# A change to a kernel

A Trainium2 kernel in raw Bass. Each change is traced through the code before it is run; then its result is given, and at the end why.

## The inputs

From the reference program:

~~~python
kernel_name = 'mk_vit_tower_d1_tok_img512_r4_0ab9c4'
~~~

The reference program's inputs, by name, type and shape:

~~~text
x: float32 [128, 3, 224, 224]
L0_tok_W: float32 [128, 2352]
L0_tok_b: float32 [128]
L0_tok_class_token: float32 [1, 128]
L0_tok_pos_embed: float32 [65, 128]
L0_attn_W_c: float32 [256, 128]
L0_ffn_ln_in_g: float32 [128]
L0_ffn_ln_in_b: float32 [128]
L0_ffn_router_w: float32 [128, 16]
L0_ffn_router_b: float32 [16]
L0_ffn_ew1: float32 [16, 128, 512]
L0_ffn_eb1: float32 [16, 512]
L0_ffn_ew2: float32 [16, 512, 128]
L0_ffn_eb2: float32 [16, 128]
L0_ffn_sw1: float32 [128, 256]
L0_ffn_sb1: float32 [256]
L0_ffn_sw2: float32 [256, 128]
L0_ffn_sb2: float32 [128]
L0_ffn_ff_ln_g: float32 [128]
L0_ffn_ff_ln_b: float32 [128]
L0_ffn_ff_w1: float32 [128, 512]
L0_ffn_ff_b1: float32 [512]
L0_ffn_ff_w2: float32 [512, 128]
L0_ffn_ff_b2: float32 [128]
~~~

## The kernel

This version passes the check below. Parts that the changes do not touch are left out, as marked.

~~~python
from contextlib import ExitStack
import numpy as np
import concourse.bass as bass
from concourse import mybir
F32 = mybir.dt.float32
F32R = mybir.dt.float32r
BF16 = mybir.dt.bfloat16
U32 = mybir.dt.uint32
I32 = mybir.dt.int32
ALU = mybir.AluOpType
ACT = mybir.ActivationFunctionType
AX = mybir.AxisListType
P = 128
D = 128
BATCH, CH, IMG, PATCH = 128, 3, 224, 28
# ... lines 16 to 20 left out
GT = 4
GTOK = GT * P
GIMG = GTOK // SEQ
GROUPS = PATCH_TILES // GT
TOKENS = TILES * P
E, DH, DS = 16, 512, 256
EC, SC = DH // P, DS // P
# ... lines 28 to 35 left out
SPARE_TILES = EXPERT_TILES - TOKENS * TOPK // EROWS
ZROWS = E * CAP + SPARE_TILES * EROWS
MAIN = 21
BLOCKS = ((0, 32), (32, 64), (64, KROWS))
EXTRA = PATCH - MAIN
W_TILES = -(-MAIN // 4)
FOURTH = 96
DVE_GAPS = [(0, 0), (0, 2), (0, 4), (1, 4), (1, 6), (1, 0), (1, 2)]
POOL_GAPS = [(0, 1), (0, 3), (0, 5), (0, 6), (0, 7), (1, 3), (1, 5), (1, 7), (1, 1)]
assert MAIN == len(BLOCKS) * EXTRA and MAIN % 4 == 1
QUADS = MAIN // 4
# ... lines 47 to 53 stand in the diff
V_SB1 = V_EB2 + E
# ... lines 55 to 62 stand in the diff
    row = np.arange(P) % SEQ
    c[:, C_MASK:C_MASK + SEQ] = np.arange(SEQ)[None] < row[:, None]
    c[:, C_MASK + SEQ - 1] = 1
    c[:, C_CLS] = row == SEQ - 1
    c[:, C_KEEP] = row != SEQ - 1
    c[:, C_IOTA:C_IOTA + E] = np.arange(E)
    c[:, C_PREF:C_PREF + P] = np.arange(P)[:, None] < np.arange(P)[None]
    c[:, C_BASE:C_BASE + E] = np.arange(E) * CAP
    c[:, C_TILE] = np.arange(P)
    return c
def build(nc, consts, x, tok_w, tok_b, cls_tok, pos, w_c, ln_g, ln_b, r_w, r_b, ew1, eb1, ew2, eb2,
          sw1, sb1, sw2, sb2, f_g, f_b, fw1, fb1, fw2, fb2, out):
    with ExitStack() as ctx:
        def sb(name, shape, dt=F32):
            return ctx.enter_context(nc.sbuf_tensor(name, shape, dt))
        def sem(name):
            return ctx.enter_context(nc.semaphore(name))
        def dram(name, shape, dt=F32):
            return nc.dram_tensor(name, shape, dt, kind="Internal").ap()
        z_rows = dram("z_rows", [ZROWS, D])
        y_rows = dram("y_rows", [EXPERT_TILES * EROWS, D])
        r_dram = dram("r_dram", [P, TILES, D])
# ... lines 85 to 93 left out
        cols = sb("cols", [P, V_END])
        sb2q = sb("sb2q", [P, 1])
        pos_t = sb("pos_t", [P, D])
        wp = sb("wp", [P, MAIN, D])
        wc = sb("wc", [P, 2, D])
        rw = sb("rw", [P, E])
        rb = sb("rb", [P, E])
        hcls = sb("hcls", [P, D])
        vcls = sb("vcls", [P, D])
# ... lines 103 to 105 left out
        XCOLS = GIMG * NP * IMG
        XZ = XCOLS // 4
        region = sb("region", [P, 2 * XCOLS])
        xb = [region[:, u * XCOLS:(u + 1) * XCOLS] for u in range(2)]
        wnat = region[:, XCOLS:XCOLS + CH * PATCH * PATCH].rearrange("h (c y x) -> h c y x", c=CH, y=PATCH)
        wlaid = region[:, XCOLS + CH * PATCH * PATCH:XCOLS + CH * PATCH * PATCH + P * MAIN]\
            .rearrange("h (r s) -> h r s", s=MAIN)
# ... lines 113 to 120 left out
        zin = [carve(EH * D).rearrange("p (h d) -> p h d", h=EH) for _ in range(4)]
        h2T = [carve(EROWS) for _ in range(2)]
        ehT = [carve(EC * EROWS).rearrange("p (c r) -> p c r", c=EC) for _ in range(2)]
        yout = [carve(EH * D).rearrange("p (h d) -> p h d", h=EH) for _ in range(2)]
        sw1_t = carve(DS)
        sw2_t = carve(SC * D).rearrange("p (c d) -> p c d", c=SC)
        fw1_t = carve(DH)
        fw2_t = carve(EC * D).rearrange("p (c d) -> p c d", c=EC)
        gat = [carve(GT * TOPK * D).rearrange("p (t k d) -> p t k d", t=GT, k=TOPK) for _ in range(2)]
        shs = carve(SC * GTOK).rearrange("p (c r) -> p c r", c=SC)
        shF = carve(GTOK)
        moe = carve(GT * D).rearrange("p (t d) -> p t d", t=GT)
        z4 = carve(GT * D).rearrange("p (t d) -> p t d", t=GT)
        h4T = carve(GTOK)
        ffs = carve(EC * GTOK).rearrange("p (c r) -> p c r", c=EC)
        oF = carve(GTOK)
        ht3 = [carve(GTOK) for _ in range(2)]
        r_res = carve(TILES * D)
# ... lines 139 to 141 left out
        xf = sb("xf", [P, QUADS * 4 * HTOK])
        xquad = [xf[:, u * 4 * HTOK:(u + 1) * 4 * HTOK].rearrange("p (q t j) -> p q t j", q=2, j=2) for u in range(QUADS)]
        xlast = sb("xlast", [P, HTOK])
        eb2_rows = xf[:, 0:E * D]
        wparts = sb("wparts", [P, 2 * DH + 2 * DS], F32R)
        h4h, h4l, hth, htl = (parts[:, i * GTOK:(i + 1) * GTOK] for i in range(4))
        fw1h, fw1l = (wparts[:, i * DH:(i + 1) * DH] for i in range(2))
        sw1h, sw1l = (wparts[:, 2 * DH + i * DS:2 * DH + (i + 1) * DS] for i in range(2))
        def tm(name):
            return sb(name, [P, GT, D])
        h = [tm(f"h{u}") for u in range(2)]
# ... lines 153 to 159 stand in the diff
        shift = xs[:, :, :].rearrange("p i s -> p (i s)")[:, 0:TILES * TOPK]
        s_t = sb("s_t", [P, GT, SEQ])
        a_bd = tm("a_bd")
        h2 = tm("h2")
        z = [tm(f"z{u}") for u in range(2)]
        rr = tm("rr")
        hT = sb("hT", [P, GTOK])
        pos0, xcls, xclsT = (rr[:, t] for t in range(3))
        vecs = rr[0:V_END, 3]
        st = sb("st", [P, GT, 6])
        mv = sb("mv", [P, GT, 2])
# ... lines 171 to 198 left out
        dsh = sb("dsh", [P, E])
        one_e = sb("one_e", [P, E])
        cum = sb("cum", [P, E])
        cmp = sb("cmp", [P, E])
        ejt = sb("ejt", [P, 2])
        tj = sb("tj", [P, 1])
        ejc = sb("ejc", [1, EXPERT_TILES], I32)
        rowj = sb("rowj", [1, EXPERT_TILES], I32)
        tail = sb("tail", [1, E], I32)
        zeros = sb("zeros", [P, EH * D])
        zsrc = zeros[:, :].rearrange("p (h d) -> p h d", h=EH)
# ... lines 210 to 219 stand in the diff
        memset_done, neghalf_set, dve_setup = sem("memset_done"), sem("neghalf_set"), sem("dve_setup")
        cls_var, cls_rstd, xcls_ready = sem("cls_var"), sem("cls_rstd"), sem("xcls_ready")
# ... lines 222 to 231 stand in the diff
        c_done, cT_ready, w_done, th_ready = sem("c_done"), sem("cT_ready"), sem("w_done"), sem("th_ready")
        t4_done, var2_ready, rstd2_ready, z_ready = sem("t4_done"), sem("var2_ready"), sem("rstd2_ready"), sem("z_ready")
        r_ready, t5_done, hT_ready, l_done = sem("r_ready"), sem("t5_done"), sem("hT_ready"), sem("l_done")
        rs_ready = sem("rs_ready")
        gate_ready, gexp_ready, m2_ready, p_done, pos_ready = (
            sem("gate_ready"), sem("gexp_ready"), sem("m2_ready"), sem("p_done"), sem("pos_ready"))
        dve_step = sem("dve_step")
        r_free, hT_free = sem("r_free"), sem("hT_free")
        z_free = [sem(f"z_free{u}") for u in range(2)]
        tab_step, tab_ready, spare_zeroed, tails_zeroed = sem("tab_step"), sem("tab_ready"), sem("spare_zeroed"), sem("tails_zeroed")
        tail_ready, past_ready, shift_ready, ejt_ready, tej_done = (
# ... lines 243 to 264 left out
        A_STEPS, R_STEPS = 7, 16
        FF_BANK = (0, 5, 1, 2)
        DVE_STEPS, DVE_STEPS3 = A_STEPS + R_STEPS, 3
        def bc(ap, shape):
            return ap.to_broadcast(shape)
        def groups(eng, first, last, body):
            assert (last - first) % 2 == 0
            with eng.Fori(0, (last - first) // 2) as i:
                for j in range(first, first + 2):
                    body(i * 2 + j, j % 2, i + j // 2)
        def one(body, g):
            body(g, g % 2, g // 2)
        def plain(eng):
            eng.sem_inc(wait_carried, 1)
        def col(n):
            return cols[:, n:n + 1]
        def half(k, u):
            return xb[k].rearrange("p (u t x) -> p u t x", u=HALVES, x=PATCH)[:, u]
        def block_parts(k, u, n):
            lo, hi = BLOCKS[n]
# ... lines 285 to 293 stand in the diff
            eng.wait_ge(tail_ready, 1)
            with eng.Fori(0, E // 8) as e:
                rows = [eng.value_load(tail[0:1, bass.ds(e * 4 + (first + n), 1)], min_val=0, max_val=ZROWS - EROWS)
                        for n in range(4)]
                for row in rows:
                    eng.dma_start(z_rows[bass.ds(row, EROWS)].rearrange("(h p) d -> p h d", p=P), zsrc)\
                       .then_inc(tails_zeroed, 16)
        block = ctx.enter_context(nc.Block())
        @block.sync
        def _(sp):
# ... lines 304 to 310 stand in the diff
                    for c in range(CH):
                        src = x[bass.ds(g * GIMG + b, 1), c].rearrange("o (n y) w -> y (o n) w", y=PATCH)
                        sp.dma_start(dst[c:KROWS:CH], src).then_inc(x_loaded[k][u], 16)
            def reload_x(g, k, u):
                sp.wait_ge(xact_ready, units_before(g - 2, u + 1))
                load_x(g, k, u)
            def stores(r, k, h, nt=GT):
                tile = r * GT - GT if nt == GT else PATCH_TILES
                sp.wait_ge(hT_ready, r + 1)
                sp.dma_start(ht_dram[:, bass.ds(tile, nt)],
# ... lines 321 to 363 left out
            sp.wait_ge(xunit_used, units_before(GROUPS, 0))
# ... lines 365 to 383 left out
            with sp.Fori(1, 1 + GROUPS) as i:
                for n in range(4):
                    expert_loads(i * 4 + n, 4 + n)
                sp.dma_start(r_res[:, bass.ds(i * GTOK - GTOK, GTOK)].rearrange("p (t d) -> p t d", t=GT),
                             r_dram[:, bass.ds(i * GT - GT, GT)]).then_inc(r_loaded, 16)
            sp.dma_start(r_res[:, PATCH_TILES * D:], r_dram[:, PATCH_TILES]).then_inc(r_loaded, 16)
# ... lines 390 to 396 left out
            def store_out(q, nt=GT):
                sp.wait_ge(out_ready, q + 2)
                res = r_res.rearrange("p (t d) -> p t d", d=D)
# ... lines 400 to 413 left out
            store_out(GROUPS - 5)
            load_ht(GROUPS, 0, (GROUPS - 5) * 6 + 12, 1)
            for q in range(GROUPS - 4, GROUPS):
                store_out(q)
            store_out(GROUPS, 1)
            sp.wait_ge(out_stored, 16 * TILES)
        @block.scalar
        def _(act):
            loads = [(vecs[V_EB1:V_EB2], eb1.rearrange("e (c p) -> (e c) p", p=P)),
                     (vecs[V_EB2:V_SB1], eb2), (vecs[V_SB1:V_SB2], sb1.rearrange("(c p) -> c p", p=P)),
# ... lines 424 to 430 stand in the diff
                     (rb[:, :], r_b.partition_broadcast(P))]
# ... lines 432 to 439 stand in the diff
                n = min(4, MAIN - 4 * b)
                act.wait_ge(wp_t, b + 1)
                act.activation(wp[:, 4 * b:4 * b + n].rearrange("p x h -> p (x h)"), bank[b][:, 0:n * P], ACT.Copy)\
                   .then_inc(wp_ready, 1)
            act.wait_ge(setup_t, 1)
            act.activation(cols[:, :], bank[7][:, 0:V_END], ACT.Copy).then_inc(cols_ready, 1)
            act.wait_ge(setup_t, 2)
            act.activation(xclsT, bank[7][:, P:2 * P], ACT.Copy).then_inc(xclsT_ready, 1)
            act.activation(xs[:, :, SEQ - 1], bank[7][:, P:P + GIMG], ACT.Copy)
            act.wait_ge(cols_ready, 1)
            def copy_units(g, k, lo, hi):
                for n in range(lo, hi):
                    u, i = divmod(n, UNITS)
                    for j in range(len(BLOCKS)):
                        if 4 * i <= j * EXTRA < 4 * i + 4:
                            act.wait_ge(block_moved, g * (HALVES * len(BLOCKS)) + (u * len(BLOCKS) + j + 1))
                    if n >= UNITS or not (isinstance(g, int) and g == 0):
                        act.wait_ge(xunit_used, units_before(g, u - 1) + (i + 1))
                    src = half(k, u)
                    if i < QUADS:
                        ins = act.activation(xquad[i].rearrange("p q t j -> p t q j"),
                                             src[:, :, 4 * i:4 * i + 4].rearrange("p t (q j) -> p t q j", j=2), ACT.Copy)
# ... lines 462 to 470 stand in the diff
                act.activation(xs[:, :, 0:SEQ - 1], t2[:, :].rearrange("p (i s) -> p i s", s=SEQ)[:, :, 0:SEQ - 1],
                               ACT.Copy).then_inc(xT_ready, 1)
            def take_z(g, k, h, nt=GT):
                if not (isinstance(g, int) and g == 0):
                    act.wait_ge(hT_free, g * 16)
                act.wait_ge(t5_done, g + 1)
                act.activation(hT[:, 0:nt * P], t5[:, 0:nt * P], ACT.Identity, scale=col(V_LG), bias=col(V_LB))\
                   .then_inc(hT_ready, 1)
            def take_r(g, k, h, nt=GT):
                if not (isinstance(g, int) and g == 0):
                    act.wait_ge(r_free, g * 16)
                act.wait_ge(rs_ready, g + 1)
                for t in range(nt):
                    ins = act.activation(rr[:, t], h2[:, t], ACT.Identity, scale=rs1[:, t:t + 1], bias=rs2[:, t:t + 1])
# ... lines 485 to 491 left out
            def take_a(g):
                act.wait_ge(t3_done, g + 1)
                act.activation(aT[:, :], t3[:, :], ACT.Copy).then_inc(aT_ready, 1)
            def take_c(g):
                act.wait_ge(c_done, g + 1)
                act.activation(cT[:, :], c_ps[:, :], ACT.Copy).then_inc(cT_ready, 1)
            def take_w(g, nt=GT):
                act.wait_ge(w_done, g + 1)
                act.activation(th[:, 0:nt * P], w_ps[:, 0:nt * P], ACT.Tanh, scale=0.5).then_inc(th_ready, 1)
            def body(g, k, h, ahead=2, nt=GT):
                def high(lo, hi):
                    if ahead:
                        copy_units(g + 1, 1 - k, lo, hi)
                def high_next(lo, hi):
                    if ahead > 1:
                        copy_units(g + 2, k, lo, hi)
                high(4, 5)
                take_x(g)
                high(5, 7)
                take_s(g)
                high(7, 9)
                take_a(g)
                high(9, 10)
                take_c(g)
                high(10, 12)
# ... lines 517 to 532 stand in the diff
            body(GROUPS - 2, 0, GROUPS // 2 - 1, ahead=1)
            body(GROUPS - 1, 1, GROUPS // 2 - 1, ahead=0)
            one(take_z, GROUPS)
            one(take_r, GROUPS)
            route_b(GROUPS)
            zero_tails(act, E // 2)
            def take_in(j, n):
                act.wait_ge(h2l_ready, j - 1) if n > 1 else None
                act.wait_ge(tin_done, j + 1)
                act.activation(h2T[n % 2], bank[0][:, 0:EROWS], ACT.Identity, scale=col(V_LG), bias=col(V_LB))\
                   .then_inc(h2T_ready, 1)
            def silus(j, n, ahead=True):
                ex = act.value_load(ejc[0:1, bass.ds(j, 1)], min_val=0, max_val=E - 1)
                bias = [cols[:, bass.ds(ex * EC + c, 1)] for c in range(EC)]
                for c in range(EC):
                    if c == 2 and ahead:
                        take_in(j + 1, n + 1)
                    act.wait_ge(up_done, j * EC + c + 1)
                    act.activation(ehT[n % 2][:, c], bank[1 + c][:, 0:EROWS], ACT.Silu, bias=bias[c])\
# ... lines 552 to 563 left out
            for j in range(EXPERT_TILES - 4, EXPERT_TILES):
                silus(j, j, ahead=j + 1 < EXPERT_TILES)
            def silu3(n, b, dst, bias, w):
                act.wait_ge(u_done, n + 1)
                act.activation(dst[:, 0:w], bank[b][:, 0:w], ACT.Silu, bias=bias).then_inc(u_used, 1)
            def sh_silu(q, n, nt=GT):
                for c in range(SC):
                    silu3(n + c, (4 + c) % 3, shs[:, c], col(V_SB1 + c), nt * P)
            def sh_out(q, nt=GT):
                act.wait_ge(shd_done, q + 1)
                act.activation(shF[:, 0:nt * P], bank[3][:, 0:nt * P], ACT.Identity, scale=SHARED, bias=sb2q[:, 0:1])\
                   .then_inc(shF_ready, 1)
            def z_in(q, nt=GT):
                act.wait_ge(tz_done, q + 1)
                act.activation(h4T[:, 0:nt * P], bank[5][:, 0:nt * P], ACT.Identity, scale=col(V_FG), bias=col(V_FB))
                act.activation(h4h[:, 0:nt * P], bank[5][:, 0:nt * P], ACT.Identity, scale=col(V_FG), bias=col(V_FB))\
                   .then_inc(h4T_ready, 1)
            def ff_silu(q, n, nt=GT):
                for c in range(EC):
                    silu3(n + c, FF_BANK[c], ffs[:, c], col(V_FB1 + c), nt * P)
            def ff_out(q, nt=GT):
                act.wait_ge(ffd_done, q + 1)
                act.activation(oF[:, 0:nt * P], bank[4][:, 0:nt * P], ACT.Identity, bias=col(V_FB2)).then_inc(oF_ready, 1)
# ... lines 587 to 606 left out
                if sh3:
                    sh_silu(q + 3, n + 4, sh3)
            groups(act, 0, GROUPS - 4, step3)
            one(step3, GROUPS - 4)
            step3(GROUPS - 3, 1, GROUPS // 2 - 2, sh3=1)
            last = (GROUPS - 3) * 6 + 12
            step3(GROUPS - 2, 0, GROUPS // 2 - 1, sh3=0, sh2=1, n=last)
            step3(GROUPS - 1, 1, GROUPS // 2 - 1, sh3=0, sh2=0, z1=1, n=last + EC)
            step3(GROUPS, 0, GROUPS // 2, sh3=0, sh2=0, z1=0, now=1, n=last + 2 * EC)
        @block.gpsimd
        def _(pool):
# ... lines 618 to 627 stand in the diff
            pool.wait_ge(memset_done, 1)
            for u in range(2):
                at = E * CAP + u * EROWS
                pool.dma_start(z_rows[at:at + EROWS].rearrange("(h p) d -> p h d", p=P), zsrc).then_inc(z_free[u], 16)
            rstd(cls_var, 1, rstd1[:, 0:1], var1[:, 0:1], cls_rstd)
            def scatter(r, k, nt=GT):
                pool.wait_ge(z_ready, r + 1)
                pool.wait_ge(pos_ready, r + 1)
                plain(pool)
                for t in range(nt):
                    for s in range(TOPK):
# ... lines 639 to 655 left out
            pool.tensor_tensor(past, past, bc(dsh[:, :].unsqueeze(1), [P, TILES * TOPK, E]), ALU.mult)\
# ... lines 657 to 669 left out
            def gather(q, k, s, nt=GT, lo=0):
                if lo == 0:
                    if s == 0:
                        pool.wait_ge(idx_ready, q + 1)
                    if not (isinstance(q, int) and q < 2):
                        pool.wait_ge((mix0_done, mix_done)[s], q - 1)
                    plain(pool)
                for t in range(lo, nt):
# ... lines 678 to 695 left out
            gather(2, 0, 0)
            step3(0, 0, 0)
            groups(pool, 1, GROUPS - 3, step3)
            step3(GROUPS - 3, 1, GROUPS // 2 - 2, a=1)
            step3(GROUPS - 2, 0, GROUPS // 2 - 1, b=1, a=0)
            step3(GROUPS - 1, 1, GROUPS // 2 - 1, b=0, a=0)
        @block.vector
        def _(dve):
            def move_block(g, k, h, u, n):
                if n == 0:
                    dve.wait_ge(x_loaded[k][u], h * (16 * HIMG * CH) + 16 * HIMG * CH)
# ... lines 707 to 713 stand in the diff
            dve.memset(zeros[:, :], 0.0)
            dve.memset(one_e[:, :], 1.0)
            for buf in (var1, var2):
                dve.memset(buf[:, :], 1.0)
            dve.memset(rstd2[:, :], 1.0).then_inc(memset_done, 1)
            dve.wait_ge(pads_zeroed, 1)
            dve.wait_ge(ld_w, 16)
            dve.tensor_copy(wlaid[:, 0:KROWS:CH], wnat[:, 0, :, 0:MAIN]).then_inc(w_laid, 1)
            for j, (lo, hi) in enumerate(BLOCKS):
                for c in range(CH):
                    first = lo + (c - lo) % CH
                    rows = len(range(first, hi, CH))
                    y = (first - c) // CH
# ... lines 727 to 740 stand in the diff
            def link(ins):
                n[0] += 1
                ins.then_inc(dve_setup, 1)
            def settle():
                dve.wait_ge(dve_setup, n[0])
            link(dve.tensor_copy(pref[:, :], cst[:, C_PREF:C_PREF + P]))
            link(dve.tensor_copy(base[:, :], cst[:, C_BASE:C_BASE + E]))
            link(dve.tensor_tensor(hcls[:, :], hcls[:, :], pos0, ALU.mult))
            settle()
            link(dve.bn_stats(st[:, 0], hcls[:, :]))
            settle()
# ... lines 752 to 755 left out
            dve.tensor_scalar(xcls, hcls[:, :], mv[:, 0, 0:1], rstd1[:, 0:1], ALU.subtract, ALU.mult)\
               .then_inc(xcls_ready, 1)
            dve.wait_ge(xcls_ready, 1)
            link(dve.tensor_scalar(vcls[:, :], xcls, cst[:, C_CLS:C_CLS + 1], None, ALU.mult))
            dve.wait_ge(cols_ready, 1)
            dve.tensor_scalar(sb2q[:, :], col(V_SB2), SHARED, None, ALU.mult).then_inc(sb2q_ready, 1)
# ... lines 762 to 770 left out
            def normalise(dst, src, mv, scale, nt):
                for t in range(nt):
                    ins = dve.tensor_scalar(dst[:, t], src[:, t], mv[:, t, 0:1], scale[:, t:t + 1],
                                            ALU.subtract, ALU.mult)
                return ins
            mask3 = bc(mask.unsqueeze(1), [P, GT, SEQ])
            def attend_norm(g, k, link, settle):
                dve.wait_ge(h_ready, g + 1)
                stats(lambda t: h[k][:, t], GT, st, mv, link, settle)
                dve.tensor_scalar(var1[:, :], mv[:, :, 1], EPS, None, ALU.add).then_inc(var1_ready, 1)
            def body(r, k, h_, nt=GT, attn=True, ahead=2):
                m = [0]
                nk = nt * TOPK
                slot = r * nk - nk if nt == GT else PATCH_TILES * TOPK
                def link(ins):
                    m[0] += 1
                    ins.then_inc(dve_step, 1)
                    return m[0]
                def settle(n):
                    dve.wait_ge(dve_step, r * DVE_STEPS + n)
                def move(n):
                    if ahead:
                        move_block(r + 1, 1 - k, h_ + k, 1, n)
                def move_next(n):
# ... lines 795 to 803 stand in the diff
                    dve.wait_ge(rstd1_ready, r + 1)
                    normalise(xh, h[k], mv, rstd1, GT).then_inc(xh_ready, 1)
                dve.wait_ge(t4_done, r + 1)
                if not (isinstance(r, int) and r == 0):
                    dve.wait_ge(r_ready, r)
                src = h[1 - k][:, 0:nt] if nt == GT else hcls[:, :].unsqueeze(1)
                settle(link(dve.scalar_tensor_tensor(out=h2[:, 0:nt], in0=t4[:, 0:nt], scalar=0.5, in1=src,
                                                     op0=ALU.mult, op1=ALU.add)))
                stats(lambda t: h2[:, t], nt, st2, mv2, link, settle)
                dve.tensor_scalar(var2[:, 0:nt], mv2[:, 0:nt, 1], EPS, None, ALU.add)
                dve.tensor_scalar(var2[:, GT:GT + nt], mv2[:, 0:nt, 1], 1.0 + EPS, EPS * EPS, ALU.mult, ALU.add)\
                   .then_inc(var2_ready, 1)
                move(1)
                if attn:
                    dve.wait_ge(s_done, r + 1)
                    for i in range(2):
                        q = slice(i * SEQ, (i + 1) * SEQ)
                        ins = dve.tensor_tensor(s_t[q], s_ps[q, :, q], mask3[q], ALU.mult)
                    settle(link(ins))
                    settle(link(dve.tensor_reduce(mx[:, :], s_t[:, :, :], AX.X, ALU.max)))
                    dve.tensor_tensor(s_t[:, :, :], s_t[:, :, :], bc(mx[:, :].unsqueeze(2), [P, GT, SEQ]),
                                      ALU.subtract).then_inc(smax_ready, 1)
                move(2)
                if attn:
                    dve.wait_ge(xh_ready, r + 1)
                    dve.scalar_tensor_tensor(out=vp[:, :, :], in0=xh[:, :, :], scalar=cst[:, C_KEEP:C_KEEP + 1],
                                             in1=bc(vcls[:, :].unsqueeze(1), [P, GT, D]), op0=ALU.mult,
# ... lines 831 to 833 left out
                    link(dve.tensor_tensor(s_t[:, :, :], s_t[:, :, :], mask3, ALU.mult))
                    settle(link(dve.reciprocal(rsm[:, :], sm[:, :])))
                    for i in range(2):
                        q = slice(i * SEQ, (i + 1) * SEQ)
                        ins = dve.tensor_tensor(a_bd[q, :, q], s_t[q], bc(rsm[q, :].unsqueeze(2), [SEQ, GT, SEQ]), ALU.mult)
# ... lines 839 to 843 left out
                settle(link(dve.tensor_tensor(rs2[:, 0:nt], mv2[:, 0:nt, 0], rstd2[:, 0:nt], ALU.mult)))
                dve.tensor_scalar(rs2[:, 0:nt], rs2[:, 0:nt], -1.0, 0.5, ALU.mult, ALU.add).then_inc(rs_ready, 1)
# ... lines 846 to 848 left out
                settle(link(dve.tensor_tensor(lg[:, 0:nt], l_ps[:, 0:nt], bc(rb[:, :].unsqueeze(1), [P, nt, E]), ALU.add)))
# ... lines 850 to 858 left out
                dve.tensor_tensor(d18[:, 0:nt, 0:E], lg[:, 0:nt], bc(top, [P, nt, E]), ALU.subtract)
                dve.tensor_tensor(d18[:, 0:nt, E:E + TOPK], m8[:, 0:nt, 0:TOPK], bc(top, [P, nt, TOPK]),
# ... lines 861 to 863 left out
                settle(link(dve.tensor_tensor(oh[:, 0:nk], bc(iota.unsqueeze(1), [P, nk, E]),
                                              bc(i2[:, 0:nk].unsqueeze(2), [P, nk, E]), ALU.is_equal)))
# ... lines 866 to 871 left out
                base4 = bc(base[:, :].unsqueeze(1), [P, nt, E])
# ... lines 873 to 880 left out
                pp_step = link(dve.tensor_tensor(pk, pk, oh[:, 0:nk], ALU.mult))
                settle(gsm_step)
                w_out = w_all[:, bass.ds(slot, nk)].rearrange("p (t k) -> p t k", k=TOPK)
                dve.tensor_tensor(w_out, d18[:, 0:nt, E:E + TOPK], bc(rgsm[:, 0:nt].unsqueeze(2), [P, nt, TOPK]), ALU.mult)
# ... lines 885 to 895 left out
            body(GROUPS - 2, 0, GROUPS // 2 - 1, ahead=1)
            body(GROUPS - 1, 1, GROUPS // 2 - 1, ahead=0)
            body(GROUPS, 0, GROUPS // 2, attn=False, ahead=0)
            dve.wait_ge(dve_step, GROUPS * DVE_STEPS + R_STEPS)
# ... lines 900 to 911 left out
            tlink(dve.tensor_scalar(dsh[:, 1:E], nt[:, 0:E - 1], float(EROWS), float(-CAP), ALU.mult, ALU.add))
            tlink(dve.tensor_tensor_scan(cum[:, :], one_e[:, :], nt[:, :], 0.0, ALU.mult, ALU.add))
            tlink(dve.tensor_scalar(cmp[:, :], cum[:, :], cst[:, C_TILE:C_TILE + 1], None, ALU.is_le))
            tlink(dve.tensor_reduce(ejt[:, 0:1], cmp[:, :], AX.X, ALU.add))
            tlink(dve.tensor_tensor(cmp[:, :], cmp[:, :], nt[:, :], ALU.mult))
            tlink(dve.tensor_reduce(tj[:, :], cmp[:, :], AX.X, ALU.add))
            tlink(dve.tensor_scalar(tj[:, :], tj[:, :], cst[:, C_TILE:C_TILE + 1], float(-EROWS), ALU.subtract, ALU.mult))
            dve.scalar_tensor_tensor(out=ejt[:, 1:2], in0=ejt[:, 0:1], scalar=float(CAP), in1=tj[:, :], op0=ALU.mult,
                                     op1=ALU.add).then_inc(ejt_ready, 1)
            dve.wait_ge(tej_done, 1)
            tlink(dve.tensor_scalar(ejc[:, :], bank[6][0:1, 0:EXPERT_TILES], float(E - 1), None, ALU.min))
            dve.tensor_copy(rowj[:, :], bank[6][0:1, P:P + EXPERT_TILES]).then_inc(tab_ready, 1)
            grid = [P, TILES * TOPK, E]
            dve.tensor_tensor(past, bc(pos_all[:, :].unsqueeze(2), grid), bc(ebase.unsqueeze(1), grid), ALU.is_ge)\
               .then_inc(past_ready, 1)
            dve.wait_ge(tab_ready, 1)
            def rows_out(j, n, h_):
                ex = dve.value_load(ejc[0:1, bass.ds(j, 1)], min_val=0, max_val=E - 1)
                bias = eb2_rows[:, bass.ds(ex * D, D)]
# ... lines 931 to 933 left out
                dve.tensor_tensor(yout[n % 2], bank[5 + n % 2][:, 0:EROWS].rearrange("p (h d) -> p h d", h=EH),
                                  bc(bias.unsqueeze(1), [P, EH, D]), ALU.add).then_inc(yout_ready, 1)
# ... lines 936 to 947 left out
            def step2(j, n, q=0):
                static = isinstance(j, int)
# ... lines 950 to 975 left out
            tsh = tiles_of(6)
            def add_rows(q, k, s, nt, done):
                for t in range(nt):
                    w = w_all[:, bass.ds(q * (GT * TOPK) + (t * TOPK + s), 1)]
                    ins = dve.scalar_tensor_tensor(out=moe[:, t], in0=gat[k][:, t, s], scalar=w,
                                                   in1=tsh[:, t] if s == 0 else moe[:, t], op0=ALU.mult, op1=ALU.add)
                ins.then_inc(done, 1)
            def mix0(q, k, h_, nt=GT):
                dve.wait_ge(gathered[0][k], h_ * (16 * GT) + 16 * nt)
                dve.wait_ge(tsh_done, q + 1)
                if not (isinstance(q, int) and q == 0):
# ... lines 987 to 999 left out
            def norm(q, nt=GT):
# ... lines 1001 to 1007 left out
                res = r_res[:, bass.ds(q * GTOK, nt * D)].rearrange("p (t d) -> p t d", t=nt)
# ... lines 1009 to 1012 left out
            def z_out(q, nt=GT):
                dve.wait_ge(rstd4_ready, q + 1)
                if not (isinstance(q, int) and q == 0):
# ... lines 1016 to 1018 left out
            def out3(q, nt=GT):
                dve.wait_ge(tout3_done, q + 1)
                res = r_res[:, bass.ds(q * GTOK, nt * D)].rearrange("p (t d) -> p t d", t=nt)
                dve.tensor_tensor(res, tiles_of(7)[:, 0:nt], res, ALU.add).then_inc(out_ready, 1)
# ... lines 1023 to 1058 left out
            mix1(1, 1, 0)
            mix_stats(1)
            step3(0, 0, 0, out=0)
            groups(dve, 1, GROUPS - 3, step3)
            step3(GROUPS - 3, 1, GROUPS // 2 - 2, m3=1, sh3=1)
            step3(GROUPS - 2, 0, GROUPS // 2 - 1, m2=1, m3=0, sh3=0)
            step3(GROUPS - 1, 1, GROUPS // 2 - 1, m1=1, m2=0, m3=0, sh3=0)
            step3(GROUPS, 0, GROUPS // 2, m1=0, m2=0, m3=0, sh3=0)
            out3(GROUPS, 1)
        @block.tensor
        def _(pe):
# ... lines 1070 to 1087 stand in the diff
                    ins = pe.transpose(dst(t), src(t), ident)
                ins.then_inc(done, 1)
            def scores(g):
                pe.wait_ge(xT_ready, g + 1)
                for t in range(GT):
                    ins = pe.matmul(s_ps[:, t], xT[:, t * P:(t + 1) * P],
                                    xs[:, 2 * t:2 * t + 2].rearrange("p i s -> p (i s)"), start=True, stop=True)
                ins.then_inc(s_done, 1)
            def context(g):
                pe.wait_ge(vp_ready, g + 1)
                pe.wait_ge(aT_ready, g + 1)
                for t in range(GT):
                    ins = pe.matmul(c_ps[:, t * P:(t + 1) * P], vp[:, t], aT[:, t * P:(t + 1) * P], start=True, stop=True)
                ins.then_inc(c_done, 1)
            def t_th(g, nt=GT):
                pe.wait_ge(th_ready, g + 1)
                transposes(lambda t: t4[:, t], lambda t: th[:, t * P:(t + 1) * P], nt, t4_done)
            def t_zz(g, k, nt=GT):
                pe.wait_ge(z_ready, g + 1)
                transposes(lambda t: t5[:, t * P:(t + 1) * P], lambda t: z[k][:, t], nt, t5_done)
            def gates(g, k, nt=GT):
                pe.wait_ge(hT_ready, g + 1)
                for t in range(nt):
                    ins = pe.matmul(l_ps[:, t], hT[:, t * P:(t + 1) * P], rw[:, :], start=True, stop=True)
                ins.then_inc(l_done, 1)
            def ranks(g, nt=GT):
                pe.wait_ge(m2_ready, g + 1)
                pe.matmul(p_ps[:, 0:nt], pref[:, :], m2[:, 0:nt], start=True, stop=False)
                ins = pe.matmul(p_ps[:, nt], ones[:, :], m2[:, nt - 1], start=False, stop=nt == 1)
                for s in range(nt - 1):
                    if s == 0:
                        pe.matmul(p_ps[:, 1:nt], ones[:, :], m2[:, 0:nt - 1], start=False, stop=False)
                    else:
                        pe.matmul(p_ps[:, 1 + s:nt + 1], ones[:, :], m2[:, 0:nt - s], start=False, stop=False)
                if nt > 1:
                    ins = pe.matmul(p_ps[:, nt], ones[:, :], m2[:, 0], start=False, stop=True)
                ins.then_inc(p_done, 1)
# ... lines 1125 to 1133 stand in the diff
                pe.wait_ge(xh_ready, g + 1)
                transposes(lambda t: t2[:, t * P:(t + 1) * P], lambda t: xh[:, t], GT, t2_done)
                patches(3, 4)
                scores(g)
                patches(4, 8)
                pe.wait_ge(a_ready, g + 1)
                transposes(lambda t: t3[:, t * P:(t + 1) * P], lambda t: a_bd[:, t], GT, t3_done)
                patches(8, 9)
                context(g)
                t_zz(g, k, nt)
                patches(9, 10)
                gates(g, k, nt)
                patches(10, 12)
                ranks(g, nt)
                pe.matmul(w_ps[:, :], wc[:, 1], xT[:, :], start=True, stop=False)
                pe.wait_ge(cT_ready, g + 1)
                pe.matmul(w_ps[:, :], wc[:, 0], cT[:, :], start=False, stop=True).then_inc(w_done, 1)
            pe.wait_ge(ld_const, 16 * N_LOADS)
            pe.transpose(bank[7][:, 0:V_END], vecs, ident[0:V_END, 0:V_END]).then_inc(setup_t, 1)
            pe.wait_ge(cols_ready, 1)
            pe.wait_ge(xcls_ready, 1)
            pe.transpose(bank[7][:, P:2 * P], xcls, ident).then_inc(setup_t, 1)
# ... lines 1156 to 1162 stand in the diff
            t_th(GROUPS)
            t_zz(GROUPS, 0)
            gates(GROUPS, 0)
            ranks(GROUPS)
            pe.wait_ge(ejt_ready, 1)
            for c in range(2):
                ins = pe.transpose(bank[6][0:1, c * P:(c + 1) * P], ejt[:, c:c + 1], ident)
            ins.then_inc(tej_done, 1)
            def t_in(j, n, h):
                pe.wait_ge(zin_loaded[n % 4], h * 16 + 16)
                if n > 0:
                    pe.wait_ge(h2T_ready, j)
                for i in range(EH):
                    ins = pe.transpose(bank[0][:, i * P:(i + 1) * P], zin[n % 4][:, i], ident)
                ins.then_inc(tin_done, 1)
            def up(j, n, h):
# ... lines 1179 to 1181 left out
                for c in range(EC):
                    if n > 0:
                        pe.wait_ge(eh_ready, j * EC + (c + 1 - EC))
                    for i, (w, v) in enumerate(terms):
                        ins = pe.matmul(bank[1 + c][:, 0:EROWS], w[n % 2][:, c * P:(c + 1) * P], v[n % 2],
                                        start=i == 0, stop=i == len(terms) - 1)
                    ins.then_inc(up_done, 1)
            def down(j, n, h):
# ... lines 1190 to 1193 left out
                for i in range(EH):
                    for c in range(EC):
                        ins = pe.matmul(bank[5 + n % 2][:, i * P:(i + 1) * P], ehT[n % 2][:, c, i * P:(i + 1) * P],
                                        w2b[n % 4][:, c], start=c == 0, stop=c == EC - 1)
                ins.then_inc(down_done, 1)
            def step2(j, n, h, first=0):
                if not (isinstance(j, int) and j + 1 >= EXPERT_TILES):
                    t_in(j + 1, n + 1, h + (n % 4 + 1) // 4)
                if not (isinstance(j, int) and j >= EXPERT_TILES):
                    up(j, n, h)
                if n - 1 >= first and not (isinstance(j, int) and j > EXPERT_TILES):
# ... lines 1205 to 1217 left out
            def sh_up(q, n, nt=GT):
                pe.wait_ge(htl_ready, q + 1)
                for c in range(SC):
                    if not (isinstance(n, int) and n + c < 3):
                        pe.wait_ge(u_used, n + c - 2)
                    in_parts(bank[(4 + c) % 3][:, 0:nt * P], c, ((sw1h, hth), (sw1h, htl), (sw1l, hth)), nt)
            def sh_down(q, n, nt=GT):
                pe.wait_ge(u_used, n)
                for c in range(SC):
                    ins = pe.matmul(bank[3][:, 0:nt * P], sw2_t[:, c], shs[:, c, 0:nt * P], start=c == 0, stop=c == SC - 1)
                ins.then_inc(shd_done, 1)
            def t_sh(q, nt=GT):
                pe.wait_ge(shF_ready, q + 1)
                transposes(lambda t: bank[6][:, t * P:(t + 1) * P], lambda t: shF[:, t * P:(t + 1) * P], nt, tsh_done)
            def t_z(q, nt=GT):
                pe.wait_ge(z4_ready, q + 1)
                transposes(lambda t: bank[5][:, t * P:(t + 1) * P], lambda t: z4[:, t], nt, tz_done)
            def ff_up(q, n, nt=GT):
                pe.wait_ge(h4l_ready, q + 1)
                for c in range(EC):
                    if c > 1:
                        pe.wait_ge(u_used, n + (c - 3))
                    in_parts(bank[FF_BANK[c]][:, 0:nt * P], c, ((fw1h, h4h), (fw1h, h4l), (fw1l, h4h)), nt)
            def ff_down(q, n, nt, sh2, z1):
                for c in range(EC):
                    pe.wait_ge(u_used, n + c + 1)
                    ins = pe.matmul(bank[4][:, 0:nt * P], fw2_t[:, c], ffs[:, c, 0:nt * P], start=c == 0, stop=c == EC - 1)
# ... lines 1245 to 1250 left out
            def t_out3(q, nt=GT):
                pe.wait_ge(oF_ready, q + 1)
                pe.wait_ge(out_ready, q + 1)
                transposes(lambda t: bank[7][:, t * P:(t + 1) * P], lambda t: oF[:, t * P:(t + 1) * P], nt, tout3_done)
# ... lines 1255 to 1286 left out
def kernel(**inputs):
# ... lines 1288 to 1297 left out
    out = nc.dram_tensor("out_0", (BATCH, SEQ + 1, D), _mybir.dt.float32, kind="ExternalOutput").ap()
# ... lines 1299 to 1301 left out
~~~

## The check

Each version is built for the chip and then run in the instruction-level simulator with its race detector on. The run must end, and the outputs must be finite and agree with the reference within bounds. A version can fail by a data race, a semaphore race, a deadlock, NaN or inf, wrong values, a read of memory that it has not written, or a refusal by the build. The simulator fills memory that was never written with NaN and refuses most reads of bytes that still belong to an earlier tile.

## Change 1, to the kernel above

~~~diff
--- before.py
+++ after.py
@@ -47,7 +47,8 @@
 UNITS = QUADS + 1
 HALVES = 2
 HTOK, HIMG = GTOK // HALVES, GIMG // HALVES
-N_LOADS = 18
+N_LOADS = 17
+ONE_ROW = FOURTH - 1
 C_ID, C_MASK, C_CLS, C_KEEP, C_IOTA, C_PREF, C_BASE, C_TILE = 0, 128, 192, 193, 194, 210, 338, 354
 C_END = C_TILE + 1
 V_EB1, V_EB2 = 0, E * EC
@@ -55,8 +56,8 @@
 V_SB2 = V_SB1 + SC
 V_FB1 = V_SB2 + 1
 V_FB2 = V_FB1 + EC
-V_LG, V_LB, V_FG, V_FB, V_TB = V_FB2 + 1, V_FB2 + 2, V_FB2 + 3, V_FB2 + 4, V_FB2 + 5
-V_END = V_TB + 1
+V_LG, V_LB, V_FG, V_FB = V_FB2 + 1, V_FB2 + 2, V_FB2 + 3, V_FB2 + 4
+V_END = V_FB + 1
 def constants():
     c = np.zeros((P, C_END), np.float32)
     c[:, C_ID:C_ID + P] = np.eye(P)
@@ -153,7 +154,7 @@
         xh = tm("xh")
         vp = tm("vp")
         fm = sb("fm", [P, max(4 * GTOK, TILES * TOPK * E)])
-        xT, aT, cT, hF = (fm[:, i * GTOK:(i + 1) * GTOK] for i in range(4))
+        xT, aT, cT = (fm[:, i * GTOK:(i + 1) * GTOK] for i in range(3))
         th = aT
         xs = sb("xs", [P, GIMG, SEQ])
         past = fm[:, 0:TILES * TOPK * E].rearrange("p (s e) -> p s e", e=E)
@@ -210,10 +211,10 @@
         bank = [ctx.enter_context(nc.psum_tensor(f"bank{i}", [P, 512], F32)) for i in range(8)]
         def tiles_of(b, w=D):
             return bank[b][:, 0:GT * w].rearrange("p (t d) -> p t d", t=GT)
-        pa = bank[0]
-        t1, t2, s_ps, t3 = tiles_of(2), bank[3], tiles_of(1), bank[5]
+        pa = [[bank[b][:, k * HTOK:(k + 1) * HTOK].rearrange("p (u d) -> p u d", u=HALVES) for b in (0, 6)] for k in range(2)]
+        t2, s_ps, t3 = bank[3], tiles_of(1), bank[5]
         c_ps, w_ps, t4, t5 = bank[2], bank[3], tiles_of(4), bank[5]
-        l_ps = bank[6][:, 0:GT * E].rearrange("p (t e) -> p t e", t=GT)
+        l_ps = bank[7][:, P:P + GT * E].rearrange("p (t e) -> p t e", t=GT)
         p_ps = bank[7][:, 0:(GT + 1) * E].rearrange("p (t e) -> p t e", t=GT + 1)
         w_laid, pads_zeroed = sem("w_laid"), sem("pads_zeroed")
         ld_id, ld_const, ld_w = sem("ld_id"), sem("ld_const"), sem("ld_w")
@@ -222,10 +223,10 @@
         setup_t, wp_t = sem("setup_t"), sem("wp_t")
         cols_ready, xclsT_ready = sem("cols_ready"), sem("xclsT_ready")
         xact_ready, block_moved, xunit_used = sem("xact_ready"), sem("block_moved"), sem("xunit_used")
-        gap_zeroed_dve, gap_zeroed_pool = sem("gap_zeroed_dve"), sem("gap_zeroed_pool")
-        wp_ready = sem("wp_ready")
+        gap_filled_dve, gap_filled_pool = sem("gap_filled_dve"), sem("gap_filled_pool")
+        wp_ready, bias_laid = sem("wp_ready"), sem("bias_laid")
         x_loaded = [[sem(f"x_loaded{k}{u}") for u in range(HALVES)] for k in range(2)]
-        hF_ready, t1_done, h_ready = sem("hF_ready"), sem("t1_done"), sem("h_ready")
+        h_ready = sem("h_ready")
         var1_ready, rstd1_ready, xh_ready, vp_ready = sem("var1_ready"), sem("rstd1_ready"), sem("xh_ready"), sem("vp_ready")
         t2_done, xT_ready, s_done, smax_ready = sem("t2_done"), sem("xT_ready"), sem("s_done"), sem("smax_ready")
         e_ready, a_ready, t3_done, aT_ready = sem("e_ready"), sem("a_ready"), sem("t3_done"), sem("aT_ready")
@@ -285,9 +286,9 @@
             buf = half(k, u)
             hi = lo + P - FOURTH
             return buf[FOURTH:P, :, n * EXTRA:(n + 1) * EXTRA], buf[lo:hi, :, MAIN:PATCH]
-        def zero_gap(eng, g, b, done):
+        def fill_gap(eng, g, b, done):
             w = XCOLS // GIMG
-            eng.memset(xb[g][2 * 32:FOURTH, b * w:(b + 1) * w], 0.0).then_inc(done, 1)
+            eng.memset(xb[g][2 * 32:FOURTH, b * w:(b + 1) * w], 1.0).then_inc(done, 1)
         def units_before(g, u):
             return g * (HALVES * UNITS) + u * UNITS
         def zero_tails(eng, first):
@@ -304,7 +305,7 @@
             def load_x(g, k, u):
                 for b in range(u * HIMG, (u + 1) * HIMG):
                     if isinstance(g, int) and g < 2:
-                        for eng_zeroed, order in ((gap_zeroed_dve, DVE_GAPS), (gap_zeroed_pool, POOL_GAPS)):
+                        for eng_zeroed, order in ((gap_filled_dve, DVE_GAPS), (gap_filled_pool, POOL_GAPS)):
                             if (g, b) in order:
                                 sp.wait_ge(eng_zeroed, order.index((g, b)) + 1)
                     dst = xb[k][0:KROWS].rearrange("p (b n w) -> p b n w", b=GIMG, n=NP)[:, b]
@@ -424,7 +425,7 @@
                      (vecs[V_SB2:V_FB1], sb2.unsqueeze(0)), (vecs[V_FB1:V_FB2], fb1.rearrange("(c p) -> c p", p=P)),
                      (vecs[V_FB2:V_LG], fb2.unsqueeze(0)), (vecs[V_LG:V_LB], ln_g.unsqueeze(0)),
                      (vecs[V_LB:V_FG], ln_b.unsqueeze(0)), (vecs[V_FG:V_FB], f_g.unsqueeze(0)),
-                     (vecs[V_FB:V_TB], f_b.unsqueeze(0)), (vecs[V_TB:V_END], tok_b.unsqueeze(0)),
+                     (vecs[V_FB:V_END], f_b.unsqueeze(0)),
                      (pos_t[0:SEQ], pos[1:SEQ + 1]), (pos_t[SEQ:P], pos[1:SEQ + 1]),
                      (hcls[:, :], cls_tok[0].partition_broadcast(P)), (pos0, pos[0].partition_broadcast(P)),
                      (wc[:, :, :], w_c.rearrange("(k f) o -> f k o", k=2)), (rw[:, :], r_w),
@@ -432,8 +433,9 @@
             assert len(loads) == N_LOADS
             for dst, src in loads:
                 act.dma_start(dst, src).then_inc(ld_const, 16)
+            act.wait_ge(pads_zeroed, 1)
+            act.dma_start(wlaid[:, ONE_ROW, 0:1], tok_b.unsqueeze(1)).then_inc(bias_laid, 16)
             act.wait_ge(ld_w, 16)
-            act.wait_ge(pads_zeroed, 1)
             for c in range(1, CH):
                 act.activation(wlaid[:, c:KROWS:CH], wnat[:, c, :, 0:MAIN], ACT.Copy).then_inc(w_laid, 1)
             for b in range(W_TILES):
@@ -462,9 +464,6 @@
                     else:
                         ins = act.activation(xlast[:, :], src[:, :, MAIN - 1], ACT.Copy)
                     ins.then_inc(xact_ready, 1)
-            def take_patch(g):
-                act.wait_ge(xunit_used, units_before(g, HALVES))
-                act.activation(hF[:, :], pa[:, :], ACT.Identity, bias=col(V_TB)).then_inc(hF_ready, 1)
             def take_x(g):
                 act.wait_ge(t2_done, g + 1)
                 act.activation(xT, t2[:, :], ACT.Copy)
@@ -517,16 +516,12 @@
                 take_z(g, k, h, nt)
                 take_r(g, k, h, nt)
                 route_b(g, nt)
-                if ahead:
-                    take_patch(g + 1)
                 high_next(0, 1)
                 take_w(g + 1)
                 high_next(1, 4)
             take_w(0, 1)
             copy_units(0, 0, 0, HALVES * UNITS)
-            copy_units(1, 1, 0, 1)
-            take_patch(0)
-            copy_units(1, 1, 1, 4)
+            copy_units(1, 1, 0, 4)
             body(0, 0, 0, nt=1)
             groups(act, 1, GROUPS - 3, body)
             one(body, GROUPS - 3)
@@ -618,10 +613,10 @@
             pool.memset(neghalf[:, :], -0.5).then_inc(neghalf_set, 1)
             pool.wait_ge(neghalf_set, 1)
             for n in range(8):
-                zero_gap(pool, *POOL_GAPS[n], gap_zeroed_pool)
+                fill_gap(pool, *POOL_GAPS[n], gap_filled_pool)
             pool.wait_ge(wp_t, W_TILES)
-            zero_gap(pool, *POOL_GAPS[8], gap_zeroed_pool)
-            pool.wait_ge(gap_zeroed_pool, len(POOL_GAPS))
+            fill_gap(pool, *POOL_GAPS[8], gap_filled_pool)
+            pool.wait_ge(gap_filled_pool, len(POOL_GAPS))
             def rstd(var_ready, n, dst, var, ready):
                 pool.wait_ge(var_ready, n)
                 pool.tensor_tensor(dst, var, neghalf[:, 0:var.shape[1]], ALU.pow).then_inc(ready, 1)
@@ -707,7 +702,7 @@
                 dst, src = block_parts(k, u, n)
                 dve.tensor_copy(dst, src).then_inc(block_moved, 1)
             for n in range(3):
-                zero_gap(dve, *DVE_GAPS[n], gap_zeroed_dve)
+                fill_gap(dve, *DVE_GAPS[n], gap_filled_dve)
             dve.memset(wlaid, 0.0).then_inc(pads_zeroed, 1)
             dve.memset(ones[:, :], 1.0)
             dve.memset(a_bd[:, :, :], 0.0)
@@ -727,14 +722,14 @@
                     at = FOURTH + first - lo
                     dve.tensor_copy(wlaid[:, at:at + CH * (rows - 1) + 1:CH, j * EXTRA:(j + 1) * EXTRA],
                                     wnat[:, c, y:y + rows, MAIN:PATCH]).then_inc(w_laid, 1)
-            zero_gap(dve, *DVE_GAPS[3], gap_zeroed_dve)
-            zero_gap(dve, *DVE_GAPS[4], gap_zeroed_dve)
+            fill_gap(dve, *DVE_GAPS[3], gap_filled_dve)
+            fill_gap(dve, *DVE_GAPS[4], gap_filled_dve)
             dve.wait_ge(w_laid, CH + CH * len(BLOCKS))
-            zero_gap(dve, *DVE_GAPS[5], gap_zeroed_dve)
+            fill_gap(dve, *DVE_GAPS[5], gap_filled_dve)
             for j in range(len(BLOCKS)):
                 move_block(0, 0, 0, 0, j)
             dve.wait_ge(wp_t, W_TILES)
-            zero_gap(dve, *DVE_GAPS[6], gap_zeroed_dve)
+            fill_gap(dve, *DVE_GAPS[6], gap_filled_dve)
             dve.wait_ge(ld_id, 16)
             dve.wait_ge(ld_const, 16 * N_LOADS)
             n = [0]
@@ -795,9 +790,11 @@
                     if ahead > 1:
                         move_block(r + 2, k, h_ + 1, 0, n)
                 if attn:
-                    dve.wait_ge(t1_done, r + 1)
-                    dve.tensor_tensor(h[k][:, :, :], t1, bc(pos_t[:, :].unsqueeze(1), [P, GT, D]), ALU.mult)\
-                       .then_inc(h_ready, 1)
+                    dve.wait_ge(xunit_used, units_before(r, HALVES))
+                    for t in range(HTOK // P):
+                        ins = dve.tensor_tensor(h[k][:, t:GT:HTOK // P], pa[k][t], bc(pos_t[:, :].unsqueeze(1), [P, HALVES, D]),
+                                                ALU.mult)
+                    ins.then_inc(h_ready, 1)
                     attend_norm(r, k, link, settle)
                 move(0)
                 if attn:
@@ -1070,18 +1067,22 @@
             pe.wait_ge(ld_id, 16)
             pe.wait_ge(memset_done, 1)
             pe.wait_ge(w_laid, CH + CH * len(BLOCKS))
+            pe.wait_ge(bias_laid, 16)
             for s in range(MAIN):
                 ins = pe.transpose(bank[s // 4][:, (s % 4) * P:(s % 4 + 1) * P], wlaid[:, :, s], ident)
                 if s % 4 == 3 or s == MAIN - 1:
                     ins.then_inc(wp_t, 1)
-            def patch(g, lo, hi):
+            def patch(g, k, lo, hi):
+                if lo == 0 and not (isinstance(g, int) and g < 2):
+                    pe.wait_ge(h_ready, g - 1)
                 for n in range(lo, hi):
                     u, i = divmod(n, UNITS)
                     pe.wait_ge(xact_ready, units_before(g, u) + (i + 1))
-                    out_cols = pa[:, u * HTOK:(u + 1) * HTOK]
                     for s in range(4 * i, min(4 * i + 4, MAIN)):
-                        cols_in = xquad[i][:, s % 4 // 2, :, s % 2] if i < QUADS else xlast[:, :]
-                        ins = pe.matmul(out_cols, wp[:, s], cols_in, start=s == 0, stop=s == MAIN - 1)
+                        for t in range(HTOK // P):
+                            own = slice(t * P, (t + 1) * P)
+                            cols_in = xquad[i][:, s % 4 // 2, own, s % 2] if i < QUADS else xlast[:, own]
+                            ins = pe.matmul(pa[k][t][:, u], cols_in, wp[:, s], start=s == 0, stop=s == MAIN - 1)
                     ins.then_inc(xunit_used, 1)
             def transposes(dst, src, nt, done):
                 for t in range(nt):
@@ -1125,9 +1126,7 @@
             def body(g, k, h, ahead=True, nt=GT):
                 def patches(lo, hi):
                     if ahead:
-                        patch(g + 1, lo, hi)
-                pe.wait_ge(hF_ready, g + 1)
-                transposes(lambda t: t1[:, t], lambda t: hF[:, t * P:(t + 1) * P], GT, t1_done)
+                        patch(g + 1, 1 - k, lo, hi)
                 patches(0, 1)
                 t_th(g, nt)
                 patches(1, 3)
@@ -1156,7 +1155,7 @@
             pe.wait_ge(xclsT_ready, 1)
             pe.wait_ge(wp_ready, W_TILES)
             pe.matmul(w_ps[:, 0:P], wc[:, 1], xclsT, start=True, stop=True).then_inc(w_done, 1)
-            patch(0, 0, HALVES * UNITS)
+            patch(0, 0, 0, HALVES * UNITS)
             body(0, 0, 0, nt=1)
             groups(pe, 1, GROUPS - 1, body)
             body(GROUPS - 1, 1, GROUPS // 2 - 1, ahead=False)
~~~

### Trace

1. The hunks, in order.
- N_LOADS goes 18 to 17, and ONE_ROW = 95 is new.
- V_TB goes, and V_END = V_FB + 1.
- hF goes from `fm`; xT, aT and cT stay where they were.
- `pa` becomes two halves (k) of banks 0 and 6. t1 (bank 2) goes. l_ps moves from bank 6 to bank 7, columns 128 to 191.
- Semaphores: the gap pair is renamed, `bias_laid` is added, hF_ready and t1_done go.
- The gap fill writes 1.0 instead of 0.0; sync uses the new names.
- ACT: tok_b leaves `vecs` and goes by DMA to `wlaid[:, ONE_ROW, 0:1]`. take_patch goes.
- Pool and DVE: the gap calls are renamed.
- DVE body reads `pa[k][t]` directly into h[k] after a wait on xunit_used.
- PE: waits on bias_laid; patch swaps its operands, writes `pa[k][t][:, u]` and waits on h_ready. The hF wait and the t1 transposes go.

2. Counts. One entry leaves `loads`, so 17 matches the assert. `bias_laid` gets one DMA of +16 and PE waits for 16. V_LG to V_FB keep their columns, and the last slice is one row wide. These close.

3. Does the bias DMA race with other writers of wlaid? DVE zeroes wlaid, then increments pads_zeroed; ACT waits for it before issuing the DMA. ACT copies touch rows c:84:3 and DVE copies start at FOURTH = 96, so row 95 has one later writer. PE waits for `bias_laid` before the transposes. Closed. Moving the pads_zeroed wait above ld_w makes no cycle, since DVE reaches the memset without ACT.

4. Do the ones change values? wlaid was zeroed, so weight rows 84 to 94 are zero for all s, and row 95 holds tok_b only at s = 0. x loads cover `xb[k][0:KROWS]`, with the third block `(64, KROWS)`. KROWS is CH*PATCH = 84, as CH-strided rows imply. Partition 95 therefore stays 1.0. Block 2 moves rows 64 to 95 to 96 to 127, so ones reach 116 to 127, where weights for s = 14 to 20 stay zero. The bias is added exactly once.

5. Layout. HTOK = 256, so t is 0 or 1. The matmul takes K by 128 tokens as the stationary operand and wp[:, s] as K by 128 moving, giving tokens by D. Tile number is 2u + t. DVE writes `h[k][:, t:GT:2]`, tiles t and t + 2, from `pa[k][t]` over u = 0, 1. The shapes [P, 2, D] agree, and there is one PSUM input.

6. Do the start flags spoil a sum? The Trainium skill's PSUM page says a first matmul clears the bits of the whole bank in its quadrants, not the data. In unit i the two open sums are t = 0 in bank 0 and t = 1 in bank 6. Half u = 1 starts after s = 20 of half u = 0, and group g + 1 starts after group g is complete. After the setup transposes, which write bank 0 before the first patch, no printed matmul of the first phase other than patch uses bank 0 or 6. The sums stay whole.

7. l_ps in bank 7. gates(g) writes it and DVE reads it after l_done. ranks(g) waits for m2_ready, which DVE gives after that read. gates(g + 1) waits for hT_ready g + 2, behind t5_done and z_ready g + 2, which DVE gives in its next body, after its p_ps reads. ACT's setup read of bank 7, columns 128 on, precedes its hT_ready increment on a strict FIFO queue. Closed.

8. Waits lost with hF and t1. DVE now waits for xunit_used >= 12r + 12. That comes at patches(10, 12) of PE body(r − 1), after the t2, scores, t3 and context work of r − 1, so overwriting xh, vp and a_bd is still covered. PE's t2 write to bank 3 follows t_th(g), which waits for th_ready, hence ACT's take_w read. The t1 write to bank 2 is gone, and context(g + 1) waits for aT_ready, behind take_c(g). Nothing opens here.

9. Can PE write bank 0 or 6 while DVE reads it? The only guard is `if lo == 0 and not (... g < 2): pe.wait_ge(h_ready, g - 1)`.
- First trip: patch(0, 0, 0, 12) brings xunit_used to 12 and DVE may read pa[0][0], bank 0 columns 0 to 255, then pa[0][1] in bank 6. PE enters body(0) and at once runs `patches(0, 1)`, which is patch(1, 1, 0, 1). g = 1 takes no h_ready wait; it waits only for xact_ready >= 13. ACT's `copy_units(1, 1, 0, 4)` gives that without the removed take_patch(0) and without h_ready. The matmuls write bank 0 and bank 6, columns 256 to 383.
- Middle trip, PE body(5): patch(6, ...) waits for h_ready >= 5, meaning groups 0 to 4 were read. DVE may be reading group 5 from pa[1] when it sees xunit_used >= 72, while PE writes pa[0] in the same banks. h_ready = 6 is what ends that read, and PE does not wait for it.
- Last trip with work: body(GROUPS − 2) runs patch(GROUPS − 1), waiting for h_ready >= GROUPS − 2, one short of the read in flight.

10. Does another wait order that pair? After patches(0, 1), t_th(g) waits for th_ready, which is ACT work independent of DVE's h read. The first PE wait that implies that read is xh_ready g + 1, after patches(1, 3). xact_ready for units 0 to 2 of g + 1 comes from copies made ahead, in the preceding ACT body or in setup. Their block moves stand in earlier DVE work, through move_next or setup. Nothing visible orders units 0 to 2 of g + 1 against DVE's read of g.

11. Do disjoint columns save it? The k halves never share a byte, and h_ready g − 1 protects the half's own bytes. The PSUM page says a TensorE write and a VectorE read in one bank and quadrant collide even at disjoint columns, and that the guard must be by bank and quadrant. Both accesses span all 128 partitions. The old code had PE wait for hF_ready, after ACT had read bank 0, before the next patch; that wait went with the t1 block.

12. Forecast. The bias row, tile order, accumulation bits and bank 7 move all hold. What remains is an unordered TensorE write and VectorE read in banks 0 and 6, possible from the first group on and likely in time, because PE goes straight on while DVE wakes on the same increment. The expected failure is a PSUM bank conflict. The doubt is whether the detector counts disjoint columns of one bank.

Verdict before the run: it fails with a data race (chance of passing: 24 in 100).

### Result

The version failed with a data race.

~~~text
PsumBankConflict: PSUM bank conflict (core 0): DVE READ(bank0) and the earlier PE WRITE(bank0) both use PSUM bank 0, partitions 0-31, and nothing orders them: the earlier instruction is PE instruction #118 and engine DVE is only synchronized with PE instructions through #108.
Prior Instruction I-5106 :  PE Matmult wait:S[xact_ready]>=14 out=[dt.float32@bank0_set+256:[[512, 128], [1, 128]]] in=[dt.float32@wp_set+512:[[2688, 128], [1, 128]], dt.float32@xf_set+1024:[[5120, 128], [2, 128]]] start_tensor_calc=False stop_tensor_calc=False tile_size=(128, 128) tile_position=(0, 0) 
Current Instruction I-3193 : DVE TensorTensor wait:S[xunit_used]>=12 out=[dt.float32@h0_set:[[512, 128], [256, 2], [1, 128]]] in=[dt.float32@bank0_set:[[512, 128], [1, 256]], dt.float32@pos_t_set:[[128, 128], [0, 2], [1, 128]]] op=AluOpType.mult 
~~~

## Trying a fix

Steps 9 and 11 already found this fault. The message's DVE READ(bank0), behind xunit_used>=12, is group 0's read of pa[0][0]. PE instruction #118, behind xact_ready>=14 and writing at bank0_set+256, is unit 1 of patch(1, 1, 1, 3), while DVE is synchronized only through #108.

~~~diff
--- before.py
+++ after.py
@@ -212,5 +212,5 @@
         def tiles_of(b, w=D):
             return bank[b][:, 0:GT * w].rearrange("p (t d) -> p t d", t=GT)
-        pa = [[bank[b][:, k * HTOK:(k + 1) * HTOK].rearrange("p (u d) -> p u d", u=HALVES) for b in (0, 6)] for k in range(2)]
+        pa = [tiles_of(b) for b in (0, 6)]
         t2, s_ps, t3 = bank[3], tiles_of(1), bank[5]
         c_ps, w_ps, t4, t5 = bank[2], bank[3], tiles_of(4), bank[5]
@@ -792,8 +792,6 @@
                 if attn:
                     dve.wait_ge(xunit_used, units_before(r, HALVES))
-                    for t in range(HTOK // P):
-                        ins = dve.tensor_tensor(h[k][:, t:GT:HTOK // P], pa[k][t], bc(pos_t[:, :].unsqueeze(1), [P, HALVES, D]),
-                                                ALU.mult)
-                    ins.then_inc(h_ready, 1)
+                    dve.tensor_tensor(h[k][:, :, :], pa[k], bc(pos_t[:, :].unsqueeze(1), [P, GT, D]), ALU.mult)\
+                       .then_inc(h_ready, 1)
                     attend_norm(r, k, link, settle)
                 move(0)
@@ -1083,5 +1081,6 @@
                             own = slice(t * P, (t + 1) * P)
                             cols_in = xquad[i][:, s % 4 // 2, own, s % 2] if i < QUADS else xlast[:, own]
-                            ins = pe.matmul(pa[k][t][:, u], cols_in, wp[:, s], start=s == 0, stop=s == MAIN - 1)
+                            ins = pe.matmul(pa[k][:, u * (HTOK // P) + t], cols_in, wp[:, s], start=s == 0 and t == 0,
+                                            stop=s == MAIN - 1 and t == HTOK // P - 1)
                     ins.then_inc(xunit_used, 1)
             def transposes(dst, src, nt, done):
~~~

Each group now owns one bank: PE fills bank 6 while DVE reads bank 0, and h_ready g - 1 orders reuse two groups later. The new risk is two open sums in one bank. Only t = 0 starts at s = 0, so t = 1 finds its bits clear and overwrites, the pattern ranks already uses. Finished tiles of u = 0 keep their data. No count changes. A fault hidden later in the changed phase remains possible. Chance of passing: 83 in 100.

The patched version passed the check.

The run confirms that the patch cures the fault under the checker: group g fills bank 0 or 6 by its parity, and the wait on `h_ready` frees exactly that bank. It also confirms values with two open sums in one bank behind one start flag. The patched version was not run on a chip. The double buffer, the bias row and the direct read all stay; only the split of one group over two banks goes.

## Why change 1 failed

The rule is that of the Trainium skill's PSUM page: TensorE and VectorE must be kept apart by bank and quadrant, not by address. Before the change, `pe.wait_ge(hF_ready, g + 1)` held PE until ACT had read bank 0, so the next patch matmuls could not meet a reader there.

On a chip, overlapping accesses raise `PSUM_COLLISION` and mostly corrupt the read, by the same page. Whether these two overlap there is not run, though nothing prevents it.

The trace in hindsight. The forecast was right, and by the real cause: steps 9 and 11 hold. One detail is false: step 3 says that the DVE copies into `wlaid` start at `FOURTH`, but `dve.tensor_copy(wlaid[:, 0:KROWS:CH], ...)` writes rows 0, 3, up to 81. Row 95 is still not among them, so its conclusion holds.

Step 9's first trip used the first unit of group 1; the message names the next one, which step 10 includes in units 0 to 2. The result settles step 12's doubt: disjoint columns of one bank count for the checker. It names bank 0 only; bank 6 is likely the same and was not reported. Step 7 rests partly on left-out lines: DVE's read of `l_ps` is printed, but its wait for `l_done`, its reads of `p_ps` and the places where `m2_ready` and `z_ready` are given are not. The patched version keeps `l_ps` in bank 7 and passed.

To carry over. When a change double-buffers a PSUM tile and drops the wait that separated reader from next writer, check that the two buffers lie in different banks or different quadrants, or that another wait still orders the two engines; a wait that frees only the buffer's own columns does not order TensorE against a VectorE read elsewhere in the same bank and quadrant.
